# A change to a kernel

A Trainium2 kernel in raw Bass. Each change is traced through the code before it is run; then its result is given, and at the end why.

## The inputs

From the reference program:

~~~python
kernel_name = 'mk_perceiver_d1_seqx_r2_18a80c'
~~~

The reference program's inputs, by name, type and shape:

~~~text
x: float32 [4, 128, 512]
ctx_768: float32 [4, 2048, 384]
L0_xattn_Wq: float32 [512, 512]
L0_xattn_bq: float32 [512]
L0_xattn_Wk: float32 [384, 512]
L0_xattn_bk: float32 [512]
L0_xattn_Wv: float32 [384, 512]
L0_xattn_bv: float32 [512]
L0_attn_W_dq: float32 [512, 128]
L0_attn_W_uq: float32 [128, 512]
L0_attn_q_ln_g: float32 [128]
L0_attn_q_ln_b: float32 [128]
L0_attn_W_dkv: float32 [512, 128]
L0_attn_W_ukv: float32 [128, 1024]
L0_attn_kv_ln_g: float32 [128]
L0_attn_kv_ln_b: float32 [128]
L0_attn_W_o: float32 [512, 512]
L0_ffn_gate_w: float32 [16, 512]
L0_ffn_bias_e: float32 [16]
L0_ffn_up_w: float32 [16, 256, 512]
L0_ffn_down_w: float32 [16, 512, 256]
L0_ffn_shared_up: float32 [1024, 512]
L0_ffn_shared_down: float32 [512, 1024]
~~~

## The kernel

This version passes the check below. Parts that the changes do not touch are left out, as marked.

~~~python
from contextlib import ExitStack
import math
import numpy as np
import concourse.bass as bass
from concourse import mybir
P = 128
F32 = mybir.dt.float32
F32R = mybir.dt.float32r
U8 = mybir.dt.uint8
I32 = mybir.dt.int32
ALU = mybir.AluOpType
ACT = mybir.ActivationFunctionType
AX = mybir.AxisListType
SHARED_BLOCKS = 4
def layer_program(nc, x, ctx_in, wq, wkT, wv, wd, wu, woT, experts, bq, bk, bv, gate, bias_e,
                  gammas_betas, out):
    NB, S, D = x.shape
    NKEY, TD = ctx_in.shape[1:]
    DC = D // P
    TC = TD // P
    CHUNK = 512
    KT = CHUNK // P
    NCH = NKEY // CHUNK
    G = NB * NCH
    HEADS = 16
    DH = D // HEADS
    ROWS = P // DH
    HT = HEADS // ROWS
    NX = experts.shape[0]
    NE = gate.shape[2]
    NSH = NX - NE
    IC = 2
    HALF = DC * IC * P
    T = NB * S
    GROUPS, PER, TOP_GROUPS, TOP_K, ROUTED_SCALE = 4, 4, 2, 4, 2.5
    EPS = 1e-5
    SLOT = P // 2
    NQ = P // SLOT
    MORE = T // SLOT - 1
    NS = (T * TOP_K + NE * (SLOT - 1)) // SLOT
    NG = -(-NS // NQ)
    GS = NE // NQ
    ND = NQ * (NG - GS)
    NK = TOP_K * NB
    XSCALE = float(D) ** -0.5
    HSCALE = float(DH) ** -0.5
    RING = 7
    NW = 5
    W_Q, W_K, W_V, W_D, W_O = range(NW)
    assert S == P and HALF == IC * D and NE == GROUPS * PER and wd.shape[2] == 2 * P
    assert NB == 4 and HT == 4 and ROWS == 4 and NCH == KT == 4 and NSH == SHARED_BLOCKS
    with ExitStack() as es:
        def sb(name, shape, dt=F32):
            return es.enter_context(nc.sbuf_tensor(name, shape, dt))
        def at(name, shape, offset, dt=F32):
            return nc.alloc_sbuf_tensor_at(name, shape, dt, offset=offset)
        def f32(ap):
            return ap.bitcast(F32)
        def sem(name):
            return es.enter_context(nc.semaphore(name))
# ... lines 61 to 70 left out
        bq_s = sb("bq_s", [P, DC])
        bk_s = sb("bk_s", [P, DC])
        bk2 = sb("bk2", [P, DC, 2], F32R)
        gate_s = sb("gate_s", [P, DC, NE])
        gate_h = sb("gate_h", [P, DC, NE], F32R)
        gate_l = sb("gate_l", [P, DC, NE], F32R)
        bias_s = sb("bias_s", [P, NE])
        gb_s = sb("gb_s", [P, 2, 2])
        res = sb("res", [P, NB, D])
        xn = sb("xn", [P, 2, D])
        xT_at = -(-nc.sbuf_base // 32) * 32
        xT_h = sb("xT_h", [P, DC, T], F32R)
        xT_l = sb("xT_l", [P, DC, T], F32R)
        raw_at = -(-nc.sbuf_base // 32) * 32
        raw = sb("raw", [P, 2, 2 * HALF])
        qk_s_at = -(-nc.sbuf_base // 32) * 32
        qk_s = sb("qk_s", [P, 2, D])
        v_s = sb("v_s", [P, 2, D])
        hw_at = -(-nc.sbuf_base // 32) * 32
# ... lines 90 to 94 left out
        wt_at = -(-nc.sbuf_base // 32) * 32
# ... lines 96 to 119 left out
        RING_B, S_B, QK_B, WV_B, CT_B, W_B = (RING * KT * TD * 4, 2 * NKEY * 4, 2 * TC * T * 4, 2 * TC * D * 4,
                                              4 * TC * CHUNK * 4, 4 * HALF * 4)
        EXPERT_B = 2 * HALF * 4
# ... lines 123 to 130 left out
        wx_at = dw_at + W_B - NE * EXPERT_B
        def wx_place(e):
            return wx_at + e * EXPERT_B
# ... lines 134 to 142 left out
        UW = at("UW", [P, 4 * HALF], uw_at, F32R)
        DW = at("DW", [P, 4 * HALF], dw_at, F32R)
# ... lines 145 to 156 left out
        def hwT(u):
            even = hwT_first if u < NB * ROWS // 2 else hwT_last
            return (even, hwT_odd)[u % 2][:, u % ROWS // 2, :]
        def aT(b, i):
            return (aT_first if b < NB // 2 else aT_last)[:, i, :]
# ... lines 162 to 170 left out
        def u_part(e, i):
            return u_w[e][i] if e < 2 else uw2[e - 2][:, i, :]
        def d_part(e, i):
            return d_w[e][i] if e < 2 else dw2[e - 2][:, i, :]
        def inner(first, second, e, m):
            return (first if e < 2 else second)[:, e % 2, m, :]
        WX = at("WX", [P, NE * 2 * HALF], wx_at)
        NXS, NYS = 4, 3
        xs = at("xs", [P, NXS, D], raw_at)
        xsT = at("xsT", [P, 2, D], raw_at + NXS * D * 4)
        hs = at("hs", [P, 2, IC * P], raw_at + (NXS + 2) * D * 4)
        hsT = at("hsT", [P, 2, IC * P], raw_at + (NXS + 3) * D * 4)
        ys = at("ys", [P, NYS, D], qk_s_at)
        up_copy = [at(f"up_copy{i}", [P, NQ, HALF], xT_at + i * NQ * HALF * 4) for i in range(2)]
        down_copy = [at(f"down_copy{i}", [P, NQ, HALF], (ring_at, hw_at)[i]) for i in range(2)]
        yr = at("yr", [P, NB, TOP_K, D], wx_at)
        row_no = at("row_no", [P, P], masked_at)
        s_cw = at("s_cw", [P, NG], hnb_at)
        from_row = at("from_row", [P, NG], hnb_at + 4 * NG, I32)
        to_row = at("to_row", [P, NG], hden_at, I32)
        slot_expert = at("slot_expert", [P, ND], hden_at + 4 * NG, I32)
        group_row = at("group_row", [P, NG], hrd_at)
        spare_row = at("spare_row", [P, NG], hrd_at + 4 * NG)
        entry_no = at("entry_no", [P, TOP_K, NB], hrd_at + 8 * NG)
        after = [qk_at + QK_B]
        def small(name, shape, dt=F32):
            o = after[0]
            after[0] += -(-math.prod(shape[1:]) // 8) * 32
            assert after[0] <= wx_place(8)
            return at(name, shape, o, dt)
# ... lines 201 to 217 left out
        s_ent, s_free = (at(n, [P, NG], raw_at + 4352 + 128 * i) for i, n in enumerate(("s_ent", "s_free")))
# ... lines 219 to 225 left out
        x_rows = nc.dram_tensor("x_rows", (T, D), F32, kind="Internal").ap()
        y_rows = nc.dram_tensor("y_rows", (T * TOP_K + NG * P, D), F32, kind="Internal").ap()
        bank = [es.enter_context(nc.psum_tensor(f"bank{i}", [P, 512], F32)) for i in range(8)]
# ... lines 229 to 233 left out
        LO_Q, LO_V, LO_D, LO_O = 1, 2, 3, 4
# ... lines 235 to 244 left out
        qkv_mm, qkv_ok, hs_mm, hnb_ok, exp_ok, hrd_ok, hw_ok, hwT_mm, hwT_ok, a_mm, ahi_ok, alo_ok, wo_mm, x2_ok = (sem(n) for n in (
            "qkv_mm", "qkv_ok", "hs_mm", "hnb_ok", "exp_ok", "hrd_ok", "hw_ok", "hwT_mm", "hwT_ok", "a_mm", "ahi_ok", "alo_ok", "wo_mm", "x2_ok"))
        lg_mm, rexp_ok, sel_ok, cnt_mm, cnt_ok, ent_ok, ent_mm, idx_ok = (sem(n) for n in (
            "lg_mm", "rexp_ok", "sel_ok", "cnt_mm", "cnt_ok", "ent_ok", "ent_mm", "idx_ok"))
        up_mm, relu_ok, sq_ok, g_ok, acc_mm, base_ok, y_out = (sem(n) for n in (
            "up_mm", "relu_ok", "sq_ok", "g_ok", "acc_mm", "base_ok", "y_out"))
        y_ok = [sem(f"y_ok{b}") for b in range(NB)]
        rows_out = [sem(f"rows_out{b}") for b in range(NB)]
        xs_in = [sem(f"xs_in{i}") for i in range(NXS)]
        wx_in = [sem(f"wx_in{e}") for e in range(NE)]
        ys_out = [sem(f"ys_out{i}") for i in range(NYS)]
        yr_in = [sem(f"yr_in{b}") for b in range(NB)]
        xsT_mm, xsT_ok, hs_up, hs_ok, hsT_mm, hsT_ok, ys_mm, ys_ok = (sem(n) for n in (
            "xsT_mm", "xsT_ok", "hs_up", "hs_ok", "hsT_mm", "hsT_ok", "ys_mm", "ys_ok"))
        up_copied, down_copied = sem("up_copied"), sem("down_copied")
        u_lo_pool, d_lo_pool = sem("u_lo_pool"), sem("d_lo_pool")
        dve_link, pool_link = sem("dve_link"), sem("pool_link")
        IN_SLOT = (3, 2)
        NSMALL = 7
        def tok(b):
            return slice(b * S, (b + 1) * S)
        LAG = 5
        POST = NCH - 1 + LAG + 1
        U_STEP = POST + 4
        UNITS = NB * ROWS
        WO_STEP = U_STEP + ROWS - 1 + 3
        STEPS = WO_STEP + NCH * (NB - 1) + 3
        B_S, B_W, B_O, B_POST, B_A = 2, 3, 4, 5, 7
        B_ACC, B_UP = (1, B_O, B_A, B_S), ((B_POST, 0), (6, B_W))
        def rows_bank(b):
            return 1 if b < NB // 2 else B_S
        FIRST = 2
        HT_TOK = T // 2
        UP_SPLIT, DOWN_SPLIT = (25, 26), (28, 30)
        UP_STEP = ((26, 27), (28, 28))
        DOWN_STEP = ((30, 31), (31, 32))
        B_XT, B_H, B_HT, B_Y = (0, B_POST), (6, B_W), (1, B_O), (B_A, B_S)
        def half_bank(e, h):
            return B_UP[e][0] if h else B_POST
        def half(h):
            return slice(h * HT_TOK, (h + 1) * HT_TOK)
        def t_bank(g, t):
            return (0, 1, 2 if g == 0 else 6 if g < U_STEP else 0)[t]
        def hs_bank(u):
            return 0 if u % 2 and U_STEP + u > G else 6
        def batch_at(step, first):
            b, r = divmod(step - first, NCH)
            return b if r == 0 and 0 <= b < NB else None
        def unit_at(step, lag):
            u = step - U_STEP - lag
            return u if 0 <= u < UNITS else None
# ... lines 296 to 300 left out
        def _(sp):
# ... lines 302 to 304 left out
            def load_chunk(g):
                b, c = divmod(g, NCH)
                if g >= RING:
                    sp.wait_ge(o_mm, g - RING + 1)
                src = ctx_in[b, c * CHUNK:(c + 1) * CHUNK, :].rearrange("(p k) t -> p k t", k=KT)
                sp.dma_start(ring[:, g % RING], src).then_inc(ctx_at[g % RING], 16)
            def load_item(n, src, cols):
                sp.dma_start(raw[:, n % 2, 0:cols], src.rearrange("p c n -> p (c n)")).then_inc(raw_in[n % 2], 16)
# ... lines 313 to 336 left out
            def load_expert(e):
                sp.dma_start(raw[:, e % 2, :], experts[e]).then_inc(raw_in[e % 2], 16)
# ... lines 339 to 341 left out
            def load_routed(e):
                o = e * 2 * HALF
                sp.dma_start(WX[:, o:o + 2 * HALF], experts[NSH + e]).then_inc(wx_in[e], 16)
            sp.wait_ge(o_mm, G)
            for e in (0, 1, 2):
# ... lines 347 to 355 left out
            load_routed(3)
            sp.wait_ge(up_mm, IC * NSH)
            load_routed(8)
            sp.wait_ge(acc_mm, FIRST)
            load_routed(4)
            load_routed(5)
            sp.wait_ge(ent_mm, 1)
            load_routed(12)
            sp.wait_ge(idx_ok, 1)
            load_routed(7)
            sp.wait_ge(acc_mm, FIRST + 1)
            load_routed(6)
            sp.wait_ge(acc_mm, NSH)
            for e in (9, 13, 14, 15):
                load_routed(e)
            for i in range(NYS):
                sp.wait_ge(ys_out[i], 16 * len(range(i, NG, NYS)))
            sp.wait_ge(acc_mm, NSH)
            for b in range(NB):
                o = b * P * TOP_K
                sp.dma_start(yr[:, b], y_rows[o:o + P * TOP_K, :].rearrange("(p k) d -> p k d", k=TOP_K)).then_inc(yr_in[b], 16)
            for b in (0, 1, 3, 2):
                sp.wait_ge(y_ok[b], 1)
                sp.dma_start(out[b], res[:, b, :]).then_inc(y_out, 16)
            sp.wait_ge(y_out, 16 * NB)
        @block.gpsimd
        def _(pool):
            nc.gpsimd.memset(ident[:], 0.0).then_inc(pool_link, 1)
            nc.gpsimd.memset(upper[:], 0.0).then_inc(pool_link, 1)
            nc.gpsimd.memset(earlier[:], 1.0).then_inc(pool_link, 1)
            nc.gpsimd.memset(lowest[:], -3.4e38).then_inc(consts, 1)
            nc.gpsimd.memset(mhalf[:], -0.5).then_inc(consts, 1)
            nc.gpsimd.memset(ones[:], 1.0)
            pool.wait_ge(pool_link, 3)
            nc.gpsimd.affine_select(out=ident[:], in_=ident[:], compare_op=ALU.not_equal, fill=1.0, base=0,
                                    pattern=[[-1, P]], channel_multiplier=1).then_inc(consts, 1)
            nc.gpsimd.affine_select(out=upper[:], in_=upper[:], compare_op=ALU.is_ge, fill=1.0, base=0,
                                    pattern=[[-1, P]], channel_multiplier=1).then_inc(consts, 1)
            nc.gpsimd.affine_select(out=earlier[:], in_=earlier[:], compare_op=ALU.is_gt, fill=0.0, base=0,
                                    pattern=[[1, NE], [-1, NE]], channel_multiplier=0).then_inc(consts, 1)
            pool.wait_ge(consts, 5)
            def numbers_of(dst, pattern, base=0, by_partition=0):
                return nc.gpsimd.iota(dst[:], pattern, base=base, channel_multiplier=by_partition, allow_small_or_imprecise_dtypes=True)
            numbers_of(slot_no, [[1, ND]])
            numbers_of(own_row, [[SLOT, NE]])
            numbers_of(filled, [[SLOT, MORE]], SLOT)
            numbers_of(place_no, [[1, TOP_K]]).then_inc(numbers, 1)
            def inverse_root(n):
                pool.wait_ge(var_ok, n + 1)
                nc.gpsimd.tensor_tensor(rstd[:, n:n + 1], var[:, n:n + 1], mhalf[:, 0:1], ALU.pow).then_inc(rstd_ok, 1)
            for n in range(NB):
                inverse_root(n)
            pool.wait_ge(w_hi, W_Q + 1)
            nc.gpsimd.tensor_tensor(wq_l[:, 0:HALF], raw[:, 0, 0:HALF], f32(wq_h[:, 0:HALF]), ALU.subtract).then_inc(w_lo_pool, 1)
            pool.wait_ge(w_hi, W_K + 1)
            nc.gpsimd.tensor_tensor(wk_l, raw[:, 1, 0:DC * TD], f32(wk_h), ALU.subtract).then_inc(w_lo_pool, 1)
            pool.wait_ge(xn_ok, NB)
            pool.wait_ge(small_in, 16 * NSMALL)
            nc.gpsimd.tensor_tensor(res[:], res[:], bv_s[:].unsqueeze(1).to_broadcast([P, NB, D]), ALU.add).then_inc(bv_ok, 1)
            for step in range(1, STEPS):
                if (b := batch_at(step, POST + 1)) is not None:
                    inverse_root(norm_no["middle", b])
                if (b := batch_at(step, POST + 2)) is not None:
                    pool.wait_ge(var2_ok, b + 1)
                    nc.gpsimd.tensor_tensor(rstd2[:, b, :], var2[:, b, :], mhalf[:, 0:2], ALU.pow).then_inc(rstd2_ok, 1)
                if (u := unit_at(step, 1)) is not None:
                    b, r = divmod(u, ROWS)
                    pool.wait_ge(hrd_ok, u + 1)
                    w3 = hw[:, u % 2, :].rearrange("p (j k) -> p j k", j=HT)
                    rd = hrd[:, b, r * HT:(r + 1) * HT].unsqueeze(2).to_broadcast([P, HT, P])
                    nc.gpsimd.tensor_tensor(w3, w3, rd, ALU.mult).then_inc(hw_ok, 1)
                if (b := batch_at(step, WO_STEP)) is not None:
                    n = norm_no["last", b]
                    inverse_root(n)
                    pool.wait_ge(xn_ok, n + 1)
                    nc.gpsimd.dma_start(x_rows[tok(b), :], xn[:, n % 2, :]).then_inc(rows_out[b], 16)
            numbers_of(row_no, [[1, P]])
            numbers_of(group_row, [[P, NG]])
            numbers_of(spare_row, [[P, NG]], T * TOP_K + 1, 1)
            numbers_of(entry_no, [[1, TOP_K], [TOP_K * P, NB]], 1, TOP_K).then_inc(numbers, 1)
            pool.wait_ge(u_hi, NSH)
            nc.gpsimd.tensor_tensor(u_part(NSH - 1, 1), raw[:, 1, 0:HALF], f32(u_part(NSH - 1, 0)), ALU.subtract).then_inc(u_lo_pool, 1)
            pool.wait_ge(d_hi, NSH)
            nc.gpsimd.tensor_tensor(d_part(NSH - 1, 1), raw[:, 1, HALF:2 * HALF], f32(d_part(NSH - 1, 0)), ALU.subtract).then_inc(d_lo_pool, 1)
            def gather_rows(s):
                if s >= NXS:
                    pool.wait_ge(xsT_mm, s - NXS + 1)
                nc.gpsimd.indirect_dma_start(
                    out=xs[:, s % NXS, :], out_offset=None, in_=x_rows,
                    in_offset=bass.IndirectOffsetOnAxis(ap=from_row[:, s:s + 1], axis=0),
                ).then_inc(xs_in[s % NXS], 16)
            def scatter_rows(s):
                pool.wait_ge(ys_ok, s + 1)
                nc.gpsimd.indirect_dma_start(
                    out=y_rows, out_offset=bass.IndirectOffsetOnAxis(ap=to_row[:, s:s + 1], axis=0),
                    in_=ys[:, s % NYS, :], in_offset=None,
                ).then_inc(ys_out[s % NYS], 16)
            for b in range(NB):
                pool.wait_ge(rows_out[b], 16)
            pool.wait_ge(idx_ok, 1)
            pool.wait_ge(d_lo_pool, 1)
            for s in range(NXS):
                gather_rows(s)
            for s in range(NXS, NG + NXS - 1):
                if s < NG:
                    gather_rows(s)
                if s - NXS - 3 >= 0:
                    scatter_rows(s - NXS - 3)
            for s in range(NG - 4, NG):
                scatter_rows(s)
            pool.wait_ge(base_ok, NB)
            pool.wait_ge(yr_in[NB - 1], 16)
            for k in range(TOP_K):
                last = nc.gpsimd.tensor_tensor(res[:, NB - 1, :], res[:, NB - 1, :], yr[:, NB - 1, k, :], ALU.add)
                if k < TOP_K - 1:
                    last.then_inc(pool_link, 1)
                    pool.wait_ge(pool_link, 4 + k)
            last.then_inc(y_ok[NB - 1], 1)
        @block.scalar
        def _(act_e):
            copy = nc.scalar.copy
            def item_hi(n, dst, cols):
                act_e.wait_ge(raw_in[n % 2], 16 * (n // 2 + 1))
                copy(dst, raw[:, n % 2, 0:cols]).then_inc(w_hi, 1)
            def up_hi(e):
                act_e.wait_ge(raw_in[e % 2], (e // 2 + IN_SLOT[e % 2] + 1) * 16)
                copy(u_part(e, 0), raw[:, e % 2, 0:HALF]).then_inc(u_hi, 1)
            def down_hi(e):
                copy(d_part(e, 0), raw[:, e % 2, HALF:2 * HALF]).then_inc(d_hi, 1)
            def rows_hi(n, b, src):
                act_e.wait_ge(xT_mm, n + 1)
                copy(xT_h[:, :, tok(b)], src[:, :].rearrange("p (c t) -> p c t", c=DC)).then_inc(xhi_ok, 1)
            def chunk_hi(g, t):
                act_e.wait_ge(cT_mm, TC * g + t + 1)
                if g >= 2 and t == 0:
                    act_e.wait_ge(s_mm, g - 1)
                copy(cT[:, g % 2, 0, t, :], bank[t_bank(g, t)][:]).then_inc(cThi_ok, 1)
            def squares(e):
                for m in range(IC):
                    a = act[:, e % 2, m, :]
                    act_e.wait_ge(up_mm, IC * e + m + 1)
                    act_e.wait_ge(g_ok, FIRST + e % 2 + 1)
                    nc.scalar.activation(a, bank[B_UP[e % 2][m]][:], ACT.Relu).then_inc(relu_ok, 1)
                    act_e.wait_ge(relu_ok, IC * e + m + 1)
                    nc.scalar.activation(inner(gh, gh2, e, m), a, ACT.Square)
                    nc.scalar.activation(a, a, ACT.Square).then_inc(sq_ok, 1)
            def squares_half(e, h):
                k = FIRST * h + e + 1
                a = act[:, e, :, half(h)]
                act_e.wait_ge(up_mm, k)
                nc.scalar.activation(a, bank[half_bank(e, h)][:].rearrange("p (m t) -> p m t", m=IC), ACT.Relu).then_inc(relu_ok, 1)
                act_e.wait_ge(relu_ok, k)
                nc.scalar.activation(gh[:, e, :, half(h)], a, ACT.Square)
                nc.scalar.activation(a, a, ACT.Square).then_inc(sq_ok, 1)
# ... lines 510 to 522 left out
            def chunk_weights(b, c):
                act_e.wait_ge(xnb_ok, b + 1)
                w = sc[:, b % 2, c * CHUNK:(c + 1) * CHUNK]
                nc.scalar.activation(w, w, ACT.Exp, bias=xnb[:, b:b + 1], scale=XSCALE,
                                     accum_out=xden[:, NCH * b + c:NCH * b + c + 1]).then_inc(w_ok, 1)
# ... lines 528 to 612 left out
            def group_hidden(g):
                act_e.wait_ge(hs_up, g + 1)
                if g >= 2:
                    act_e.wait_ge(hsT_mm, g - 1)
                nc.scalar.activation(hs[:, g % 2, :], bank[B_H[g % 2]][:, 0:IC * P], ACT.Relu).then_inc(hs_ok, 1)
            def group_hidden_T(g):
                act_e.wait_ge(hsT_mm, g + 1)
                if g >= 2:
                    act_e.wait_ge(ys_mm, g - 1)
                nc.scalar.activation(hsT[:, g % 2, :], bank[B_HT[g % 2]][:, 0:IC * P], ACT.Square).then_inc(hsT_ok, 1)
            def group_results(g):
                act_e.wait_ge(ys_mm, g + 1)
                if g >= NYS:
                    act_e.wait_ge(ys_out[g % NYS], 16 * (g // NYS))
                nc.scalar.activation(ys[:, g % NYS, :], bank[B_Y[g % 2]][:], ACT.Identity,
                                     scale=s_cw[:, g:g + 1]).then_inc(ys_ok, 1)
            act_e.wait_ge(idx_ok, 1)
            for g in range(NG + 2):
                if g < NG:
                    group_hidden(g)
                if 1 <= g <= NG:
                    group_hidden_T(g - 1)
                if g >= 2:
                    group_results(g - 2)
        @block.vector
        def _(dve):
            V_ = nc.vector
            links = [0]
            def link(ins):
                links[0] += 1
                ins.then_inc(dve_link, 1)
                dve.wait_ge(dve_link, links[0])
            def item_lo(n, hi, lo, cols):
                dve.wait_ge(w_hi, n + 1)
                V_.tensor_tensor(lo, raw[:, n % 2, 0:cols], f32(hi), ALU.subtract).then_inc(w_lo, 1)
            def up_lo(e):
                dve.wait_ge(u_hi, e + 1)
                V_.tensor_tensor(u_part(e, 1), raw[:, e % 2, 0:HALF], f32(u_part(e, 0)), ALU.subtract).then_inc(u_lo, 1)
            def down_lo(e):
                dve.wait_ge(d_hi, e + 1)
                V_.tensor_tensor(d_part(e, 1), raw[:, e % 2, HALF:2 * HALF], f32(d_part(e, 0)), ALU.subtract).then_inc(d_lo, 1)
            def moments(n, b):
                link(V_.bn_stats(stats[:, n, :], res[:, b, :]))
                link(V_.bn_aggr(mv[:, n, :], stats[:, n, :]))
                V_.tensor_scalar(var[:, n:n + 1], mv[:, n, 1:2], EPS, None, ALU.add).then_inc(var_ok, 1)
            def normalise(n, b):
                if n >= 2:
                    dve.wait_ge(xT_mm, n - 1)
                    kind, before = order[n - 2 - NB][1:] if n - 2 >= NB else ("first", 0)
                    if kind == "last":
                        dve.wait_ge(rows_out[before], 16)
                dve.wait_ge(rstd_ok, n + 1)
                V_.tensor_scalar(xn[:, n % 2, :], res[:, b, :], mv[:, n, 0:1], rstd[:, n:n + 1],
                                 ALU.subtract, ALU.mult).then_inc(xn_ok, 1)
            def rows_lo(n, b, src):
                dve.wait_ge(xhi_ok, n + 1)
                V_.tensor_tensor(xT_l[:, :, tok(b)], src[:, :].rearrange("p (c t) -> p c t", c=DC),
                                 f32(xT_h[:, :, tok(b)]), ALU.subtract).then_inc(xlo_ok, 1)
            def mask_and_max(u, between=lambda: None):
                b, r = divmod(u, ROWS)
                s3 = bank[hs_bank(u)][:].rearrange("p (j k) -> p j k", j=HT)
                dve.wait_ge(hs_mm, u + 1)
                link(V_.scalar_tensor_tensor(out=masked[:].rearrange("p (j k) -> p j k", j=HT), in0=s3, scalar=0.0,
                                             in1=upper[:].unsqueeze(1).to_broadcast([P, HT, P]), op0=ALU.is_equal, op1=ALU.max))
                link(V_.copy_predicated(bank[hs_bank(u)][:], masked[:], lowest[:, 0:1].to_broadcast([P, HT * P])))
                between()
                V_.tensor_reduce(out=hnb[:, b, r * HT:(r + 1) * HT], in_=s3, op=ALU.max, axis=AX.X,
                                 negate=True).then_inc(hnb_ok, 1)
            def inverse_sums(u):
                b, r = divmod(u, ROWS)
                dve.wait_ge(exp_ok, u + 1)
                V_.reciprocal(hrd[:, b, r * HT:(r + 1) * HT], hden[:, b, r * HT:(r + 1) * HT]).then_inc(hrd_ok, 1)
            def gated(e):
                for m in range(IC):
                    dve.wait_ge(sq_ok, IC * e + m + 1)
                    V_.tensor_tensor(inner(gl, gl2, e, m), act[:, e % 2, m, :], f32(inner(gh, gh2, e, m)), ALU.subtract).then_inc(g_ok, 1)
            def gated_half(e, h):
                dve.wait_ge(sq_ok, FIRST * h + e + 1)
                V_.tensor_tensor(gl[:, e, :, half(h)], act[:, e, :, half(h)], f32(gh[:, e, :, half(h)]), ALU.subtract).then_inc(g_ok, 1)
            def flat(t):
                return t[:].rearrange("p b e -> p (b e)")
            def ranks(dst, c1, c2, v, n):
                mine = v[:].unsqueeze(3).to_broadcast([P, NB, n, n])
                other = v[:].unsqueeze(2).to_broadcast([P, NB, n, n])
                V_.tensor_tensor(c1[:], other, mine, ALU.is_gt)
                link(V_.tensor_tensor(c2[:], other, mine, ALU.is_equal))
                link(V_.tensor_tensor(c2[:], c2[:], earlier[:, 0:n, 0:n].unsqueeze(1).to_broadcast([P, NB, n, n]), ALU.mult))
                link(V_.tensor_tensor(c1[:], c1[:], c2[:], ALU.add))
                link(V_.tensor_reduce(out=dst[:], in_=c1[:], op=ALU.add, axis=AX.X))
# ... lines 702 to 719 left out
            def weights():
                link(V_.tensor_tensor(flat(r_w), flat(r_sel), flat(r_sco), ALU.mult))
                link(V_.tensor_reduce(out=r_sum[:], in_=r_w[:], op=ALU.add, axis=AX.X))
                link(V_.tensor_scalar(r_sum[:], r_sum[:], 1e-20, None, ALU.add))
                link(V_.reciprocal(r_sum[:], r_sum[:]))
                V_.scalar_tensor_tensor(out=r_cw[:], in0=r_w[:], scalar=ROUTED_SCALE, in1=r_sum[:].unsqueeze(2).to_broadcast([P, NB, NE]),
                                        op0=ALU.mult, op1=ALU.mult)
                link(V_.tensor_tensor(r_is[:], flat(r_rank).unsqueeze(1).to_broadcast([P, TOP_K, NB * NE]),
                                      place_no[:].unsqueeze(2).to_broadcast([P, TOP_K, NB * NE]), ALU.is_equal))
                by_place(cw4, r_cw)
            def by_place(dst, values):
                link(V_.tensor_tensor(r_at[:], r_is[:], flat(values).unsqueeze(1).to_broadcast([P, TOP_K, NB * NE]), ALU.mult))
                link(V_.tensor_reduce(out=dst[:], in_=r_at[:].rearrange("p k (b e) -> p (k b) e", b=NB), op=ALU.add, axis=AX.X))
            def rows_of_groups():
# ... lines 734 to 746 left out
                link(V_.scalar_tensor_tensor(out=own, in0=number, scalar=float(SLOT), in1=r_back[:].unsqueeze(1).to_broadcast([P, NB, NE]),
                                             op0=ALU.is_lt, op1=ALU.mult))
                V_.tensor_tensor(r_pos[:], r_pos[:], own, ALU.add).then_inc(cnt_ok, 1)
                dve.wait_ge(cnt_ok, 1)
                by_place(pos4, r_pos)
# ... lines 752 to 760 left out
                V_.tensor_tensor(in_group[:, :, NG:2 * NG], r_eq[:], cw4[:].unsqueeze(2).to_broadcast([P, NK, NG]),
                                 ALU.mult).then_inc(ent_ok, 1)
            def slot_experts():
                link(V_.tensor_tensor(r_end[:], r_base[:], r_nt[:], ALU.add))
                link(V_.tensor_tensor(r_ended[:], slot_no[:].unsqueeze(2).to_broadcast([P, ND, NE]),
                                      r_end[:].unsqueeze(1).to_broadcast([P, ND, NE]), ALU.is_ge))
                link(V_.tensor_reduce(out=s_exp[:], in_=r_ended[:], op=ALU.add, axis=AX.X))
                link(V_.tensor_scalar(slot_expert[:], s_exp[:], float(NE - 1), None, ALU.min))
            def group_entries():
                dve.wait_ge(ent_mm, 1)
                V_.tensor_copy(s_cw[:], bank[B_POST][:, NG:2 * NG])
                link(V_.tensor_copy(s_ent[:], bank[B_POST][:, 0:NG]))
                V_.tensor_scalar(s_int[:], s_ent[:], 1.0, 0.0, ALU.subtract, ALU.max)
                link(V_.scalar_tensor_tensor(out=s_free[:], in0=s_ent[:], scalar=0.0, in1=spare_row[:], op0=ALU.is_equal, op1=ALU.mult))
                V_.tensor_scalar(from_row[:], s_int[:], 2, None, ALU.logical_shift_right)
                V_.scalar_tensor_tensor(out=to_row[:], in0=s_ent[:], scalar=1.0, in1=s_free[:],
                                        op0=ALU.subtract, op1=ALU.add).then_inc(idx_ok, 1)
            for b in range(NB):
                dve.wait_ge(x_in[b], 16)
                moments(b, b)
            for b in range(NB):
                normalise(b, b)
            dve.wait_ge(w_hi, W_Q + 1)
            V_.tensor_tensor(wq_l[:, HALF:2 * HALF], raw[:, 0, HALF:2 * HALF], f32(wq_h[:, HALF:2 * HALF]),
                             ALU.subtract).then_inc(w_lo, 1)
            for b in range(NB):
                rows_lo(b, b, bank[4 + b])
            def chunk_lo(g, t):
                dve.wait_ge(cThi_ok, TC * g + t + 1)
                V_.tensor_tensor(cT[:, g % 2, 1, t, :], bank[t_bank(g, t)][:], f32(cT[:, g % 2, 0, t, :]),
                                 ALU.subtract).then_inc(cTlo_ok, 1)
            dve.wait_ge(small_in, 16 * NSMALL)
            link(V_.tensor_copy(bk2[:, :, 0], bk_s[:]))
            V_.tensor_tensor(bk2[:, :, 1], bk_s[:], f32(bk2[:, :, 0]), ALU.subtract).then_inc(small_ok, 1)
            link(V_.tensor_copy(gate_h[:], gate_s[:]))
            V_.tensor_tensor(gate_l[:], gate_s[:], f32(gate_h[:]), ALU.subtract).then_inc(small_ok, 1)
            for t in range(TC):
                chunk_lo(0, t)
            for j in range(DC):
                dve.wait_ge(qhi_ok, j + 1)
                V_.scalar_tensor_tensor(out=qT_l[:, j, :], in0=bank[4 + j][:], scalar=bq_s[:, j:j + 1],
                                        in1=f32(qT_h[:, j, :]), op0=ALU.add, op1=ALU.subtract).then_inc(qlo_ok, 1)
            for t in range(TC):
                dve.wait_ge(qkhi_ok, t + 1)
                V_.tensor_tensor(qk_l[:, t, :], bank[4 + t][:], f32(qk_h[:, t, :]), ALU.subtract).then_inc(qklo_ok, 1)
            dve.wait_ge(c_mm, 1)
            V_.tensor_reduce(out=ccol[:], in_=bank[3][:, 0:2 * NB].rearrange("p (b i) -> p b i", b=NB),
# ... lines 808 to 912 left out
            def group_rows(g):
                dve.wait_ge(xsT_mm, g + 1)
                if g >= 2:
                    dve.wait_ge(hs_up, g - 1)
                V_.tensor_copy(xsT[:, g % 2, :], bank[B_XT[g % 2]][:]).then_inc(xsT_ok, 1)
            def named(g):
                d = NQ * (g - GS)
                _, values = nc.values_load_multi_w_load_instructions(
                    slot_expert[0:1, d:d + NQ], engines=[mybir.EngineType.DVE], min_val=0, max_val=NE - 1)
                return values
            def copy_up(g, expert):
                if g == GS:
                    dve.wait_ge(up_mm, IC * NSH)
                    for e in range(NE):
                        dve.wait_ge(wx_in[e], 16)
                if g >= GS + 2:
                    dve.wait_ge(hs_up, g - 1)
                for q in range(NQ):
                    last = V_.tensor_copy(up_copy[g % 2][:, q, :], WX[:, bass.ds(expert[q] * (2 * HALF), HALF)])
                last.then_inc(up_copied, 1)
            def copy_down(g, expert):
                if g == GS:
                    dve.wait_ge(acc_mm, NSH)
                if g >= GS + 2:
                    dve.wait_ge(ys_mm, g - 1)
                for q in range(NQ):
                    last = V_.tensor_copy(down_copy[g % 2][:, q, :], WX[:, bass.ds(expert[q] * (2 * HALF) + HALF, HALF)])
                last.then_inc(down_copied, 1)
            group_rows(0)
            dve.wait_ge(acc_mm, NSH)
            for b in range(NB):
                V_.tensor_tensor(res[:, b, :], bank[B_ACC[b]][:], res[:, b, :], ALU.add).then_inc(base_ok, 1)
            for g in range(NG + 1):
                if g - 1 >= GS:
                    copy_down(g - 1, named(g - 1))
                if g + 1 < NG:
                    group_rows(g + 1)
                if GS <= g + 2 < NG:
                    copy_up(g + 2, named(g + 2))
            for b in range(NB - 1):
                dve.wait_ge(yr_in[b], 16)
                for k in range(TOP_K):
                    last = V_.tensor_tensor(res[:, b, :], res[:, b, :], yr[:, b, k, :], ALU.add)
                    if k < TOP_K - 1:
                        link(last)
                last.then_inc(y_ok[b], 1)
        @block.tensor
        def _(pe):
            mm = nc.tensor.matmul
            def split_mm(dst, a, b, start, stop):
                mm(dst, a[0], b[1], start=start, stop=False)
                mm(dst, a[0], b[0], start=False, stop=False)
                return mm(dst, a[1], b[0], start=False, stop=stop)
            def rows_T(n, dst):
                pe.wait_ge(xn_ok, n + 1)
                for c in range(DC):
                    last = nc.tensor.transpose(dst[:, c * P:(c + 1) * P], xn[:, n % 2, c * P:(c + 1) * P], ident[:])
                last.then_inc(xT_mm, 1)
# ... lines 971 to 973 left out
            def chunk_T(g, t):
                if t == 0:
                    pe.wait_ge(ctx_at[g % RING], 16 * (g // RING + 1))
                before = [TC * g_ + t_ for g_ in range(g + 1) for t_ in range(TC)
                          if TC * g_ + t_ < TC * g + t and t_bank(g_, t_) == t_bank(g, t)]
                if before:
                    pe.wait_ge(cTlo_ok, before[-1] + 1)
                elif t_bank(g, t) == 6:
                    pe.wait_ge(qklo_ok, TC)
                for k in range(KT):
                    last = nc.tensor.transpose(bank[t_bank(g, t)][:, k * P:(k + 1) * P], ring[:, g % RING, k, t * P:(t + 1) * P], ident[:])
                last.then_inc(cT_mm, 1)
# ... lines 986 to 1011 left out
            def up(e):
                pe.wait_ge(u_lo, min(e + 1, NSH - 1))
                if e == NSH - 1:
                    pe.wait_ge(u_lo_pool, 1)
                for m in range(IC):
                    for c in range(DC):
                        o = c * IC * P + m * P
                        last = split_mm(bank[B_UP[e % 2][m]][:], (u_part(e, 0)[:, o:o + P], u_part(e, 1)[:, o:o + P]),
                                        (xT_h[:, c, :], xT_l[:, c, :]), c == 0, c == DC - 1)
                    last.then_inc(up_mm, 1)
            def down_tile(e, b, first=False, final=False):
                for m in range(IC):
                    o = m * D
                    last = split_mm(bank[B_ACC[b]][:], (inner(gh, gh2, e, m)[:, tok(b)], inner(gl, gl2, e, m)[:, tok(b)]),
                                    (d_part(e, 0)[:, o:o + D], d_part(e, 1)[:, o:o + D]), first and m == 0, final and m == IC - 1)
                return last
            def down(e, final=False):
                pe.wait_ge(d_lo, min(e + 1, NSH - 1))
                if e == NSH - 1:
                    pe.wait_ge(d_lo_pool, 1)
                pe.wait_ge(g_ok, IC * (e + 1))
                for b in range(NB):
                    last = down_tile(e, b, final=final)
                last.then_inc(acc_mm, 1)
            def up_half(e, h, m):
                pe.wait_ge(u_lo, e + 1)
                for c in range(DC):
                    o = c * IC * P + m * P
                    last = split_mm(bank[half_bank(e, h)][:, m * HT_TOK:(m + 1) * HT_TOK],
                                    (u_w[e][0][:, o:o + P], u_w[e][1][:, o:o + P]),
                                    (xT_h[:, c, half(h)], xT_l[:, c, half(h)]), c == 0, c == DC - 1)
                if m == IC - 1:
                    last.then_inc(up_mm, 1)
# ... lines 1045 to 1061 left out
            def early(u):
                return u % ROWS != 0 and u >= ROWS + 2
# ... lines 1064 to 1076 left out
            def unit_T(u, step):
                pe.wait_ge(hw_ok, u + 1)
                if step - LAG < G:
                    pe.wait_ge(wT_ok, step - LAG + 1)
                elif u >= 1:
                    pe.wait_ge(hwT_ok, u)
                for j in range(HT):
                    last = nc.tensor.transpose(bank[B_W][:, j * P:(j + 1) * P], hw[:, u % 2, j * P:(j + 1) * P], ident[:])
                last.then_inc(hwT_mm, 1)
# ... lines 1086 to 1227 left out
            def down_half(e):
                pe.wait_ge(g_ok, FIRST + e + 1)
                for b in (2, 3):
                    last = down_tile(e, b, first=e == 0)
                last.then_inc(acc_mm, 1)
            def counts():
                pe.wait_ge(sel_ok, 1)
                pe.wait_ge(alo_ok, NB)
                sel = r_sel[:].rearrange("p b e -> p (b e)")
                mm(bank[B_A][:, 0:NB * NE], upper[:], sel, start=True, stop=False)
                for j in range(1, NB):
                    mm(bank[B_A][:, j * NE:NB * NE], ones[:, 0:1].to_broadcast([P, P]), sel[:, 0:(NB - j) * NE], start=False, stop=j == NB - 1)
                for b in range(NB):
                    last = mm(bank[B_A][:, NB * NE:(NB + 1) * NE], ones[:, 0:1].to_broadcast([P, P]), sel[:, b * NE:(b + 1) * NE], start=b == 0, stop=b == NB - 1)
                last.then_inc(cnt_mm, 1)
            def entries():
                pe.wait_ge(ent_ok, 1)
                pe.wait_ge(relu_ok, IC * FIRST + 1)
                for q in range(NK):
                    last = mm(bank[B_POST][:, 0:2 * NG], in_row[:, q, :], in_group[:, q, :], start=q == 0, stop=q == NK - 1)
                last.then_inc(ent_mm, 1)
# ... lines 1249 to 1259 left out
            def group_rows_T(g):
                pe.wait_ge(xs_in[g % NXS], 16 * (g // NXS + 1))
                if g == 0:
                    pe.wait_ge(relu_ok, IC * FIRST + 2)
                elif g == 1:
                    pe.wait_ge(idx_ok, 1)
                else:
                    pe.wait_ge(xsT_ok, g - 1)
                for c in range(DC):
                    last = nc.tensor.transpose(bank[B_XT[g % 2]][:, c * P:(c + 1) * P], xs[:, g % NXS, c * P:(c + 1) * P], ident[:])
                last.then_inc(xsT_mm, 1)
            def group_up(g):
# ... lines 1272 to 1275 left out
                else:
                    pe.wait_ge(up_copied, g - GS + 1)
                if g < 2:
                    pe.wait_ge(relu_ok, IC * NSH)
                else:
                    pe.wait_ge(hs_ok, g - 1)
                for c in range(DC):
                    for q in range(NQ):
                        o = c * IC * P
                        w = WX[:, (NQ * g + q) * 2 * HALF + o:(NQ * g + q) * 2 * HALF + o + IC * P] if g < GS else up_copy[g % 2][:, q, o:o + IC * P]
                        last = mm(bank[B_H[g % 2]][q * SLOT:(q + 1) * SLOT, 0:IC * P],
                                  xsT[:, g % 2, c * P + q * SLOT:c * P + (q + 1) * SLOT], w, start=c == 0, stop=c == DC - 1)
                last.then_inc(hs_up, 1)
            def group_hidden_T(g):
                pe.wait_ge(hs_ok, g + 1)
                if g < 2:
                    pe.wait_ge(base_ok, NB)
                else:
                    pe.wait_ge(hsT_ok, g - 1)
                for m in range(IC):
                    last = nc.tensor.transpose(bank[B_HT[g % 2]][:, m * P:(m + 1) * P], hs[:, g % 2, m * P:(m + 1) * P], ident[:])
                last.then_inc(hsT_mm, 1)
            def group_down(g):
                pe.wait_ge(hsT_ok, g + 1)
                if g >= 2:
                    pe.wait_ge(ys_ok, g - 1)
                if g >= GS:
                    pe.wait_ge(down_copied, g - GS + 1)
                for m in range(IC):
                    for q in range(NQ):
                        o = HALF + m * D
                        w = WX[:, (NQ * g + q) * 2 * HALF + o:(NQ * g + q) * 2 * HALF + o + D] if g < GS else down_copy[g % 2][:, q, m * D:(m + 1) * D]
                        last = mm(bank[B_Y[g % 2]][q * SLOT:(q + 1) * SLOT, :],
                                  hsT[:, g % 2, m * P + q * SLOT:m * P + (q + 1) * SLOT], w, start=m == 0, stop=m == IC - 1)
                last.then_inc(ys_mm, 1)
            group_rows_T(0)
            for g in range(NG + 2):
                if g < NG:
                    group_up(g)
                if 1 <= g <= NG:
                    group_hidden_T(g - 1)
                if g + 1 < NG:
                    group_rows_T(g + 1)
                if g >= 2:
                    group_down(g - 2)
def kernel(**inputs):
    import concourse.bacc as bacc
    from concourse.bass_utils import run_bass_kernel_spmd
    a = {k: np.asarray(v) for k, v in inputs.items()}
    D = a["x"].shape[2]
    def rows(w):
        return w.reshape(-1, P, w.shape[1]).transpose(1, 0, 2)
    up_w, down_w = a["L0_ffn_up_w"], a["L0_ffn_down_w"]
    inner = up_w.shape[1]
    shared_up = a["L0_ffn_shared_up"].reshape(SHARED_BLOCKS, inner, D)
    shared_down = a["L0_ffn_shared_down"].reshape(D, SHARED_BLOCKS, inner).transpose(1, 0, 2)
    ups = np.concatenate([shared_up, up_w]).transpose(0, 2, 1)
    downs = np.concatenate([shared_down, down_w]).transpose(0, 2, 1)
    n = len(ups)
    ups = ups.reshape(n, D // P, P, inner).transpose(0, 2, 1, 3).reshape(n, P, -1)
    downs = downs.reshape(n, inner // P, P, D).transpose(0, 2, 1, 3).reshape(n, P, -1)
    gb = np.stack([a["L0_attn_q_ln_g"], a["L0_attn_q_ln_b"], a["L0_attn_kv_ln_g"], a["L0_attn_kv_ln_b"]], axis=1)
    arrays = {
        "x": a["x"],
        "ctx": a["ctx_768"],
        "wq": rows(a["L0_xattn_Wq"]),
        "wkT": rows(a["L0_xattn_Wk"].T),
        "wv": rows(a["L0_xattn_Wv"]),
        "wd": rows(np.concatenate([a["L0_attn_W_dq"], a["L0_attn_W_dkv"]], axis=1)),
        "wu": rows(np.concatenate([a["L0_attn_W_uq"], a["L0_attn_W_ukv"]], axis=1)),
        "woT": rows(a["L0_attn_W_o"].T),
        "experts": np.concatenate([ups, downs], axis=2),
        "bq": a["L0_xattn_bq"].reshape(-1, P).T,
        "bk": a["L0_xattn_bk"].reshape(-1, P).T,
        "bv": a["L0_xattn_bv"],
        "gate": rows(a["L0_ffn_gate_w"].T),
        "bias_e": a["L0_ffn_bias_e"],
        "gammas_betas": gb.reshape(P, 2, 2),
    }
    nc = bacc.Bacc("TRN2", target_bir_lowering=False, num_devices=1)
    arrays = {k: np.ascontiguousarray(v) for k, v in arrays.items()}
    aps = [nc.dram_tensor(f"in_{k}", v.shape, mybir.dt.from_np(v.dtype), kind="ExternalInput").ap() for k, v in arrays.items()]
    out = nc.dram_tensor("out_y", a["x"].shape, F32, kind="ExternalOutput").ap()
    layer_program(nc, *aps, out)
    r = run_bass_kernel_spmd(nc, [{f"in_{k}": v for k, v in arrays.items()}], core_ids=[0])
    return r.results[0]["out_y"]
~~~

## The check

Each version is built for the chip and then run in the instruction-level simulator with its race detector on. The run must end, and the outputs must be finite and agree with the reference within bounds. A version can fail by a data race, a semaphore race, a deadlock, NaN or inf, wrong values, a read of memory that it has not written, or a refusal by the build. The simulator fills memory that was never written with NaN and refuses most reads of bytes that still belong to an earlier tile.

## Change 1, to the kernel above

~~~diff
--- before.py
+++ after.py
@@ -77,6 +77,7 @@
         bias_s = sb("bias_s", [P, NE])
         gb_s = sb("gb_s", [P, 2, 2])
         res = sb("res", [P, NB, D])
+        xn_at = -(-nc.sbuf_base // 32) * 32
         xn = sb("xn", [P, 2, D])
         xT_at = -(-nc.sbuf_base // 32) * 32
         xT_h = sb("xT_h", [P, DC, T], F32R)
@@ -183,7 +184,15 @@
         ys = at("ys", [P, NYS, D], qk_s_at)
         up_copy = [at(f"up_copy{i}", [P, NQ, HALF], xT_at + i * NQ * HALF * 4) for i in range(2)]
         down_copy = [at(f"down_copy{i}", [P, NQ, HALF], (ring_at, hw_at)[i]) for i in range(2)]
-        yr = at("yr", [P, NB, TOP_K, D], wx_at)
+        yr = [at(f"yr{b}", [P, TOP_K, D], (xT_at, xT_at + TOP_K * D * 4, wx_at, wx_at + TOP_K * D * 4)[b]) for b in range(NB)]
+        NL = NYS
+        zeros = at("zeros", [P, D], xn_at)
+        token_no = at("token_no", [P, T], wt_at)
+        s_token = at("s_token", [P, NL], wt_at + 4 * T)
+        of_token = at("of_token", [P, NL, T], raw_at, F32R)
+        ys_h = at("ys_h", [P, NYS, D], qk_s_at, F32R)
+        ys_l = [at(f"ys_l{i}", [P, D], (qk_s_at + NYS * D * 4, xn_at, xn_at + D * 4)[i], F32R) for i in range(NL)]
+        B_END = (0, 5, 6, 3)
         row_no = at("row_no", [P, P], masked_at)
         s_cw = at("s_cw", [P, NG], hnb_at)
         from_row = at("from_row", [P, NG], hnb_at + 4 * NG, I32)
@@ -257,6 +266,8 @@
         xsT_mm, xsT_ok, hs_up, hs_ok, hsT_mm, hsT_ok, ys_mm, ys_ok = (sem(n) for n in (
             "xsT_mm", "xsT_ok", "hs_up", "hs_ok", "hsT_mm", "hsT_ok", "ys_mm", "ys_ok"))
         up_copied, down_copied = sem("up_copied"), sem("down_copied")
+        zeros_out, token_ok, ylo_ok, end_mm, pair_ok = (sem(n) for n in ("zeros_out", "token_ok", "ylo_ok", "end_mm", "pair_ok"))
+        yr_half = sem("yr_half")
         u_lo_pool, d_lo_pool = sem("u_lo_pool"), sem("d_lo_pool")
         dve_link, pool_link = sem("dve_link"), sem("pool_link")
         IN_SLOT = (3, 2)
@@ -368,13 +379,20 @@
             sp.wait_ge(acc_mm, NSH)
             for e in (9, 13, 14, 15):
                 load_routed(e)
+            sp.wait_ge(zeros_out, 16 * NL)
             for i in range(NYS):
-                sp.wait_ge(ys_out[i], 16 * len(range(i, NG, NYS)))
-            sp.wait_ge(acc_mm, NSH)
+                sp.wait_ge(ys_out[i], 16 * len(range(i, NG - NL, NYS)))
+            sp.wait_ge(hs_up, NG)
             for b in range(NB):
-                o = b * P * TOP_K
-                sp.dma_start(yr[:, b], y_rows[o:o + P * TOP_K, :].rearrange("(p k) d -> p k d", k=TOP_K)).then_inc(yr_in[b], 16)
-            for b in (0, 1, 3, 2):
+                if b == 2:
+                    sp.wait_ge(down_copied, NG - GS)
+                y = y_rows[b * P * TOP_K:(b + 1) * P * TOP_K, :].rearrange("(p k) d -> p k d", k=TOP_K)
+                if b < NB - 1:
+                    sp.dma_start(yr[b][:], y).then_inc(yr_in[b], 16)
+                else:
+                    sp.dma_start(yr[b][:, 0:2, :], y[:, 0:2, :]).then_inc(yr_half, 16)
+                    sp.dma_start(yr[b][:, 2:4, :], y[:, 2:4, :]).then_inc(yr_in[b], 16)
+            for b in range(NB):
                 sp.wait_ge(y_ok[b], 1)
                 sp.dma_start(out[b], res[:, b, :]).then_inc(y_out, 16)
             sp.wait_ge(y_out, 16 * NB)
@@ -429,6 +447,9 @@
                     inverse_root(n)
                     pool.wait_ge(xn_ok, n + 1)
                     nc.gpsimd.dma_start(x_rows[tok(b), :], xn[:, n % 2, :]).then_inc(rows_out[b], 16)
+            pool.wait_ge(hwT_mm, UNITS)
+            pool.wait_ge(a_mm, NB)
+            numbers_of(token_no, [[1, T]])
             numbers_of(row_no, [[1, P]])
             numbers_of(group_row, [[P, NG]])
             numbers_of(spare_row, [[P, NG]], T * TOP_K + 1, 1)
@@ -456,21 +477,24 @@
             pool.wait_ge(d_lo_pool, 1)
             for s in range(NXS):
                 gather_rows(s)
+            nc.gpsimd.memset(zeros[:], 0.0).then_inc(pool_link, 1)
+            pool.wait_ge(pool_link, 4)
+            for s in range(NG - NL, NG):
+                nc.gpsimd.indirect_dma_start(
+                    out=y_rows, out_offset=bass.IndirectOffsetOnAxis(ap=to_row[:, s:s + 1], axis=0),
+                    in_=zeros[:], in_offset=None,
+                ).then_inc(zeros_out, 16)
             for s in range(NXS, NG + NXS - 1):
                 if s < NG:
                     gather_rows(s)
                 if s - NXS - 3 >= 0:
                     scatter_rows(s - NXS - 3)
-            for s in range(NG - 4, NG):
+            for s in range(NG - 4, NG - NL):
                 scatter_rows(s)
-            pool.wait_ge(base_ok, NB)
-            pool.wait_ge(yr_in[NB - 1], 16)
-            for k in range(TOP_K):
-                last = nc.gpsimd.tensor_tensor(res[:, NB - 1, :], res[:, NB - 1, :], yr[:, NB - 1, k, :], ALU.add)
-                if k < TOP_K - 1:
-                    last.then_inc(pool_link, 1)
-                    pool.wait_ge(pool_link, 4 + k)
-            last.then_inc(y_ok[NB - 1], 1)
+            for b in range(NB):
+                pool.wait_ge(yr_half if b == NB - 1 else yr_in[b], 16)
+                for k in range(0, TOP_K if b < NB - 1 else 2, 2):
+                    nc.gpsimd.tensor_tensor(yr[b][:, k, :], yr[b][:, k, :], yr[b][:, k + 1, :], ALU.add).then_inc(pair_ok, 1)
         @block.scalar
         def _(act_e):
             copy = nc.scalar.copy
@@ -624,7 +648,8 @@
                 act_e.wait_ge(ys_mm, g + 1)
                 if g >= NYS:
                     act_e.wait_ge(ys_out[g % NYS], 16 * (g // NYS))
-                nc.scalar.activation(ys[:, g % NYS, :], bank[B_Y[g % 2]][:], ACT.Identity,
+                y = ys if g < NG - NL else ys_h
+                nc.scalar.activation(y[:, g % NYS, :], bank[B_Y[g % 2]][:], ACT.Identity,
                                      scale=s_cw[:, g:g + 1]).then_inc(ys_ok, 1)
             act_e.wait_ge(idx_ok, 1)
             for g in range(NG + 2):
@@ -775,6 +800,10 @@
                 V_.tensor_scalar(from_row[:], s_int[:], 2, None, ALU.logical_shift_right)
                 V_.scalar_tensor_tensor(out=to_row[:], in0=s_ent[:], scalar=1.0, in1=s_free[:],
                                         op0=ALU.subtract, op1=ALU.add).then_inc(idx_ok, 1)
+                dve.wait_ge(idx_ok, 1)
+                link(V_.tensor_copy(s_free[:, 0:NL], from_row[:, NG - NL:NG]))
+                link(V_.tensor_scalar(s_token[:], s_ent[:, NG - NL:NG], 0.0, -float(T), ALU.is_equal, ALU.mult))
+                link(V_.tensor_tensor(s_token[:], s_token[:], s_free[:, 0:NL], ALU.add))
             for b in range(NB):
                 dve.wait_ge(x_in[b], 16)
                 moments(b, b)
@@ -942,20 +971,44 @@
             dve.wait_ge(acc_mm, NSH)
             for b in range(NB):
                 V_.tensor_tensor(res[:, b, :], bank[B_ACC[b]][:], res[:, b, :], ALU.add).then_inc(base_ok, 1)
+            def tokens_of(g):
+                i = g - (NG - NL)
+                dve.wait_ge(xsT_mm, NG - NXS + i + 1)
+                V_.tensor_scalar(of_token[:, i, :], token_no[:], s_token[:, i:i + 1], None, ALU.is_equal).then_inc(token_ok, 1)
+            def results_lo(g):
+                i = g - (NG - NL)
+                dve.wait_ge(ys_ok, g + 1)
+                V_.scalar_tensor_tensor(out=ys_l[i][:], in0=bank[B_Y[g % 2]][:], scalar=s_cw[:, g:g + 1],
+                                        in1=f32(ys_h[:, g % NYS, :]), op0=ALU.mult, op1=ALU.subtract).then_inc(ylo_ok, 1)
             for g in range(NG + 1):
                 if g - 1 >= GS:
                     copy_down(g - 1, named(g - 1))
+                if g > NG - NL:
+                    tokens_of(g - 1)
                 if g + 1 < NG:
                     group_rows(g + 1)
                 if GS <= g + 2 < NG:
                     copy_up(g + 2, named(g + 2))
+            for g in range(NG - NL, NG):
+                results_lo(g)
+            def add_row(b, k):
+                return V_.tensor_tensor(res[:, b, :], res[:, b, :], yr[b][:, k, :], ALU.add)
+            def add_last(b):
+                dve.wait_ge(end_mm, b + 1)
+                return V_.tensor_tensor(res[:, b, :], res[:, b, :], bank[B_END[b]][:], ALU.add)
             for b in range(NB - 1):
-                dve.wait_ge(yr_in[b], 16)
-                for k in range(TOP_K):
-                    last = V_.tensor_tensor(res[:, b, :], res[:, b, :], yr[:, b, k, :], ALU.add)
-                    if k < TOP_K - 1:
-                        link(last)
-                last.then_inc(y_ok[b], 1)
+                for k in (0, 2):
+                    dve.wait_ge(pair_ok, 2 * b + k // 2 + 1)
+                    link(add_row(b, k))
+                if b >= 1:
+                    for c in (0, 1) if b == 1 else (b,):
+                        add_last(c).then_inc(y_ok[c], 1)
+            dve.wait_ge(yr_in[NB - 1], 16)
+            link(add_row(NB - 1, 2))
+            link(add_row(NB - 1, 3))
+            link(add_last(NB - 1))
+            dve.wait_ge(pair_ok, 2 * NB - 1)
+            add_row(NB - 1, 0).then_inc(y_ok[NB - 1], 1)
         @block.tensor
         def _(pe):
             mm = nc.tensor.matmul
@@ -1299,6 +1352,8 @@
                 pe.wait_ge(hsT_ok, g + 1)
                 if g >= 2:
                     pe.wait_ge(ys_ok, g - 1)
+                if g - 2 >= NG - NL:
+                    pe.wait_ge(ylo_ok, g - 2 - (NG - NL) + 1)
                 if g >= GS:
                     pe.wait_ge(down_copied, g - GS + 1)
                 for m in range(IC):
@@ -1318,6 +1373,17 @@
                     group_rows_T(g + 1)
                 if g >= 2:
                     group_down(g - 2)
+            pe.wait_ge(xsT_ok, NG)
+            pe.wait_ge(hs_ok, NG)
+            pe.wait_ge(token_ok, NL)
+            for i in range(NL):
+                g = NG - NL + i
+                pe.wait_ge(ylo_ok, i + 1)
+                for b in range(NB):
+                    mm(bank[B_END[b]][:], of_token[:, i, tok(b)], ys_h[:, g % NYS, :], start=i == 0, stop=False)
+                    last = mm(bank[B_END[b]][:], of_token[:, i, tok(b)], ys_l[i][:], start=False, stop=i == NL - 1)
+                    if i == NL - 1:
+                        last.then_inc(end_mm, 1)
 def kernel(**inputs):
     import concourse.bacc as bacc
     from concourse.bass_utils import run_bass_kernel_spmd
~~~

### Trace

**Step 1. Hunks in order.**
- `xn_at` records where `xn` starts.
- `yr` becomes four tiles: two at `xT_at`, two at `wx_at`. New views: `zeros` (xn), `token_no` and `s_token` (wt_at), `of_token` (raw_at), `ys_h` (qk_s_at), `ys_l` (after ys, then xn). `B_END = (0, 5, 6, 3)`.
- New semaphores: zeros_out, token_ok, ylo_ok, end_mm, pair_ok, yr_half.
- SP waits for zeros_out, shorter ys_out counts and hs_up, then loads `yr`, with a down_copied wait ahead of batch 2 and the last batch in halves.
- Pool: `token_no` iota; `zeros` memset and three indirect writes; scatters stop at NG - NL; pair sums of `yr`.
- ACT: the last three groups write `ys_h`.
- DVE: three more instructions in `group_entries`; `tokens_of`, `results_lo`; new final sums.
- PE: a ylo_ok wait in `group_down`; final matmuls into `B_END`.

**Step 2. Constants.** D = 512 and NB = 4, so T = 512. NS = (2048 + 16*63)//64 = 47, so NG = 24, GS = 8, ND = 32. NL = NYS = 3 and NXS = 4. The merged groups are 21, 22, 23.

**Step 3. Scatter counts.** Does the shortened scatter leave any wait unmet? The loop runs s = 4..26, scattering s - 7: 0 first (s = 7), 19 last. `range(NG - 4, NG - NL)` adds 20. That makes 21 scatters, seven per ys_out slot. SP waits for `16 * len(range(i, 21, 3))` = 112. ACT at g = 23 waits for `16 * (23 // 3)` = 112 on slot 2, met by scatters 2, 5, ..., 20. All are reached.

**Step 4. pool_link.** Three increments precede; the zeros memset makes the fourth, and `pool.wait_ge(pool_link, 4)` matches. The removed final sums were the only other users of 4 and above.

**Step 5. One-hot arithmetic.** `entry_no` is 1 + k + 4p + 512b, so (entry - 1) >> 2 is the token. A free slot has entry 0: from_row is 0 and `is_equal` times -512 gives -512, which matches no `token_no`. The matmul contracts over slots, giving [token, D]. The zeros go to the `to_row` of those groups, so `yr` holds 0 where the matmul supplies the value. Spare rows are 2048 + 128g + p, inside `y_rows`. The values agree if the inputs arrive intact.

**Step 6. Where the inputs of s_token live.** The new instructions follow the increment of idx_ok:
`V_.scalar_tensor_tensor(out=to_row[:], ...).then_inc(idx_ok, 1)`
`dve.wait_ge(idx_ok, 1)`
`link(V_.tensor_copy(s_free[:, 0:NL], from_row[:, NG - NL:NG]))`
`link(V_.tensor_scalar(s_token[:], s_ent[:, NG - NL:NG], ...))`
`link(V_.tensor_tensor(s_token[:], s_token[:], s_free[:, 0:NL], ALU.add))`

The addresses come from `raw_at + 4352 + 128 * i`: `s_ent` covers raw_at + 4352..4447 and `s_free` raw_at + 4480..4575. `xs = at("xs", [P, NXS, D], raw_at)` has slots of 2048 bytes, so slot 2 is raw_at + 4096..6143. Both small tiles lie inside xs slot 2.

Who writes slot 2, and when? Pool runs `pool.wait_ge(idx_ok, 1)`, `pool.wait_ge(d_lo_pool, 1)`, then `gather_rows(s)` for s = 0..3. For s = 2 the condition `s >= NXS` is false, so no further wait is taken.

Before the change, the to_row instruction was the last reader of `s_ent` and `s_free`, and its increment released the gather. Now three DVE instructions use those bytes after it.

**Step 7. Can another wait order them?** d_lo_pool is incremented by Pool's own subtraction, and rows_out by the x_rows DMAs. Neither depends on the new DVE instructions. These increment only dve_link, which Pool never waits on. In the other direction, DVE waits for idx_ok, its own increment, and for dve_link; it takes no xs_in wait here. The engines synchronise only through semaphores, as the Trainium skill's architecture page states, so the gather's write of xs[:, 2, :] is unordered with the write of `s_free` and the reads of `s_ent` and `s_free`. `group_entries` is called from left-out lines, but idx_ok is raised inside its printed body ahead of these instructions, so no call site can order them.

The damage runs both ways: gathered rows can spoil the token numbers, and the late copy to `s_free` can put three token numbers into gathered row data of group 2.

**Step 8. zeros against ys_l[1].** `zeros` and `ys_l[1]` share xn_at. Three DMAs read `zeros`; `results_lo(22)` writes the bytes after ys_ok 23, and DVE never waits on zeros_out. SP does, but the DVE waits that follow SP's loads (pair_ok) come after `results_lo`. The DMA page has semaphore increments land after every earlier write of that SDMA engine, so the later gathers' full xs_in counts may cover these DMAs on the chip. Whether the race detector credits that is not shown. This remains a second, less certain race.

**Step 9. of_token over xs.** Slot i of `of_token` is exactly xs slot i. `tokens_of` waits for xsT_mm at 21 + i, when group 20 + i has been transposed; groups 20, 21, 22 are the last users of slots 0, 1, 2. This access closes.

**Step 10. Remaining places.**
- `yr[0..1]` cover up_copy's bytes; `sp.wait_ge(hs_up, NG)` closes them. `yr[2..3]` lie in `WX`; down_copied at 16 closes the DVE reads.
- Matmul operands are float32r views, written by ACT or DVE in that type.
- `results_lo` reads one PSUM tensor, after ACT's read by ys_ok; banks 7 and 2 are reused only behind `ylo_ok`.
- Banks 0 and 5 wait for xsT_ok at 24, bank 6 for hs_ok at 24. Bank 3's last reader is base_ok, taken by `group_hidden_T`.
- The neighbours of `token_no` at wt_at are set in left-out lines, so its overlap with `down_copy[1]` is not decided here.

**Step 11. Forecast.** The race of step 6 exists on every schedule, because no semaphore joins the two sides, and it comes before the expert groups run. Step 8's possible race comes much later. No deadlock or build refusal was found ahead of them. The forecast is a data race between the gather into xs slot 2 and DVE's late use of `s_ent` and `s_free`.

Verdict before the run: it fails with a data race (chance of passing: 5 in 100).

### Result

The version failed with a data race.

~~~text
RaceCondition: Single-core race (core 0)
WRITE(xs_79) without proper synchronization with prior op READ(s_ent_138) which is DVE instruction #341, but this WRITE is only synchronized with DVE instructions through #339. The current op is SDMA packets on SWDGE queue 0 (qPoolDynamic) engines 0,1,2,3,4,5,6,7,8,9,10,11,12,13,14,15 (#6 on engine 0).
Prior Instruction I-1967 : DVE TensorScalarPtr wait:S[dve_link]>=125 out=[dt.float32@s_token_94_set:[[3, 128], [1, 3]]] in=[dt.float32@s_ent_138_set+21:[[24, 128], [1, 3]], 0, -512] op0=AluOpType.is_equal reverse0=False op1=AluOpType.mult reverse1=False apply_transpose=False is_tensor_scalar_addr=False is_scalar_tensor_tensor=False is_tensor_tensor_scan=False negate_second_output=False  update:S[dve_link]++1
Current Instruction I-376 :  PL DMACopy out=[dt.float32@xs_79_set+1024:[[2048, 128], [1, 512]]] in=[dt.float32@x_rows_set:[[512, 512], [1, 512]], dt.int32@from_row_102_set+2:[[24, 128], [1, 1]], R[Pool_last_index_374]] queue=qPoolDynamic mode=Copy oob_is_err=True cce_op=AluOpType.bypass single_packet=False ant_dge_precooked=False  update:S[xs_in2]+=16
~~~

## Trying a fix

Step 6 found this fault: the gather's write to xs_79 at +1024, slot 2, is ordered only through DVE #339, while I-1967, DVE #341, reads s_ent_138 for s_token. Releasing idx_ok after the third new instruction repairs it; a zeros_out wait also closes step 8's doubtful reuse.

~~~diff
--- before.py
+++ after.py
@@ -799,10 +799,10 @@
                 link(V_.scalar_tensor_tensor(out=s_free[:], in0=s_ent[:], scalar=0.0, in1=spare_row[:], op0=ALU.is_equal, op1=ALU.mult))
                 V_.tensor_scalar(from_row[:], s_int[:], 2, None, ALU.logical_shift_right)
-                V_.scalar_tensor_tensor(out=to_row[:], in0=s_ent[:], scalar=1.0, in1=s_free[:],
-                                        op0=ALU.subtract, op1=ALU.add).then_inc(idx_ok, 1)
-                dve.wait_ge(idx_ok, 1)
+                link(V_.scalar_tensor_tensor(out=to_row[:], in0=s_ent[:], scalar=1.0, in1=s_free[:],
+                                             op0=ALU.subtract, op1=ALU.add))
                 link(V_.tensor_copy(s_free[:, 0:NL], from_row[:, NG - NL:NG]))
                 link(V_.tensor_scalar(s_token[:], s_ent[:, NG - NL:NG], 0.0, -float(T), ALU.is_equal, ALU.mult))
-                link(V_.tensor_tensor(s_token[:], s_token[:], s_free[:, 0:NL], ALU.add))
+                V_.tensor_tensor(s_token[:], s_token[:], s_free[:, 0:NL], ALU.add).then_inc(idx_ok, 1)
+                dve.wait_ge(idx_ok, 1)
             for b in range(NB):
                 dve.wait_ge(x_in[b], 16)
@@ -990,4 +990,5 @@
                 if GS <= g + 2 < NG:
                     copy_up(g + 2, named(g + 2))
+            dve.wait_ge(zeros_out, 16 * NL)
             for g in range(NG - NL, NG):
                 results_lo(g)
~~~

Pool's gathers now follow the last use of s_ent and s_free, and idx_ok still rises once. The added link counts itself. The zeros_out wait cannot deadlock, since those three DMAs need only idx_ok, Pool's own work and the memset. What remains is a hidden second fault: the left-out layout around wt_at could let down_copy[1] overwrite token_no, and the final sums have not been reached yet. Chance of passing: 72 in 100.

The patched version passed the check.

The run confirms that the reported race is cured. The patched version was not run on a chip. The `zeros_out` wait was not tested alone and likely adds more order than needed. Other waiters on `idx_ok` are now held behind `s_token` as well. The try's "need only" is false: Pool also takes `pool.wait_ge(rows_out[b], 16)` and `pool.wait_ge(d_hi, NSH)` first. Its layout worry rested on left-out lines.

## Why change 1 failed

The rule: a DVE use of bytes that Pool's gather overwrites must be ordered before it by a semaphore. It comes from the Trainium skill's architecture page: engines are ordered only by semaphores, and unsynced access is a real hazard. Before change 1, the instruction that writes `to_row` was the last use of `s_ent` and `s_free` and carried the increment. A chip is exposed too; no run on a chip shows whether the gather would arrive first.

The trace in hindsight. Steps 6 and 7 decided it.

Step 10 has two false closings. "Bank 3's last reader is base_ok": base_ok follows reads of `B_ACC`, banks 1, 4, 7, 2. Bank 3 is `B_H[1]`, last read by ACT's `group_hidden(23)` and closed by `pe.wait_ge(hs_ok, NG)`. "banks 7 and 2 are reused only behind `ylo_ok`": among the merged groups that wait is taken for g = 23 alone, bank 2; group 22 takes bank 7 behind ys_ok 21.

Step 8's second race is not established. Within one ring a later packet's write comes after an earlier packet's read. Group 22's gather is issued after the DMAs that read `zeros`, and `results_lo(22)` follows its full xs_in count, so the order likely holds if both use the same rings. The patched version waits for zeros_out there.

Step 10 left the overlap of `token_no` undecided, since it rests on left-out lines; the check accepted that layout in the patched version.

To carry over. When instructions are added after the one whose semaphore releases a DMA or another engine, compare every address they read or write with the bytes that the released work writes, and every address they write with the bytes that it reads, since the old increment covers only the uses before it.
